# A change to a kernel

A Trainium2 kernel in raw Bass. Each change is traced through the code before it is run; then its result is given, and at the end why.

## The inputs

From the reference program:

~~~python
kernel_name = 'mk_gnn_ffn_d1_gnn_r32_0107b0'
~~~

The reference program's inputs, by name, type and shape:

~~~text
x: float32 [625, 256]
src: int32 [20000]
dst: int32 [20000]
L0_gnn_W0: float32 [512, 256]
L0_gnn_b0: float32 [256]
L0_gnn_W1: float32 [512, 256]
L0_gnn_b1: float32 [256]
L0_gnn_W2: float32 [512, 256]
L0_gnn_b2: float32 [256]
L0_gnn_Wf: float32 [1024, 256]
L0_gnn_bf: float32 [256]
L0_ffn_Wg: float32 [256, 8]
L0_ffn_bg: float32 [8]
L0_ffn_W1: float32 [8, 256, 512]
L0_ffn_b1: float32 [8, 512]
L0_ffn_W2: float32 [8, 512, 256]
L0_ffn_b2: float32 [8, 256]
~~~

## The kernel

This version passes the check below. Parts that the changes do not touch are left out, as marked.

~~~python
import concourse.bass as bass
from concourse import mybir
from contextlib import ExitStack
import numpy as np
NODES = 625
EDGES = 20000
D = 256
LEVELS = 3
EXPERTS = 8
HID = 512
EPS = 1e-5
P = 128
NT = -(-NODES // P)
NPAD = NT * P
LAST = NODES - (NT - 1) * P
KC = D // P
HC = HID // P
EP = 125
ET = EDGES // EP
EH = 2
EQ = ET // EH
assert EP * ET == EDGES and EQ * EH == ET and EQ <= P
CT = 4
CHUNKS = ET // CT
UNROLL = 8
RING = 4
TURNS = CHUNKS // UNROLL
WD = 36
AW = NPAD + WD
MAX_PASSES = -(-NODES // WD)
LOW = 32
BR = LOW + LEVELS + 1
KEY = 1024
assert 2 * CT * EP < 4096
SEGMENTS = [0, 2, 4, TURNS]
SEG_TILES = [[0, 1], [2], [3, 4]]
WARM_DEGREE, WARM_NORM, WARM_GATE, WARM_ROUTE, WARM_GATHER = 10, 12, 4, 10, 24
MAX_TILES = (2 * NODES + EXPERTS * (P - 1)) // P
MIN_PAIRS = -(-2 * NODES // P) // 2
MAX_PAIRS = MAX_TILES // 2
SLOT_TILES = 2 * (MAX_PAIRS + 2)
SPARE = NODES
def build(nc, x, src, dst, W, B, Wf, bf, Wg, bg, W1, b1, W2, b2, out):
    f32, f32r = mybir.dt.float32, mybir.dt.float32r
    bf16, i32, i16, u32 = mybir.dt.bfloat16, mybir.dt.int32, mybir.dt.int16, mybir.dt.uint32
    ALU = mybir.AluOpType
    ACT = mybir.ActivationFunctionType
    AX = mybir.AxisListType
    ds = bass.ds
    ctx = ExitStack()
    with ctx:
        def sb(name, shape, dt, scope=ctx):
            return scope.enter_context(nc.sbuf_tensor(name, shape, dt))
        def sem(name):
            return ctx.enter_context(nc.semaphore(name))
# ... lines 56 to 61 left out
        ident = sb("ident", [P, P], f32)
# ... lines 63 to 67 left out
        std = sb("std", [P, NT], f32)
        rstd = sb("rstd", [P, NT], f32)
        var_eps = sb("var_eps", [P, NT], f32)
        newton = sb("newton", [P, NT], f32)
        iota_lo = sb("iota_lo", [P, P, CT], i16)
        gnn = ExitStack()
        w_stage = sb("w_stage", [P, 3, KC, D], f32, gnn)
        w_hi = sb("w_hi", [P, 2, KC, 3 * D], f32r, gnn)
        w_lo = sb("w_lo", [P, 2, KC, 3 * D], f32r, gnn)
# ... lines 77 to 121 left out
        ffn = ExitStack()
        b1_bc = sb("b1_bc", [P, EXPERTS, HID], f32, ffn)
        b2_bc = sb("b2_bc", [P, EXPERTS, D], f32, ffn)
        xc = sb("xc", [P, NT, D], f32, ffn)
# ... lines 126 to 144 left out
        slot_of = sb("slot_of", [P, 2, NT], f32, ffn)
        slot_i = sb("slot_i", [P, 2, NT], i32, ffn)
        pos_i = sb("pos_i", [P, 2, NT], i32, ffn)
        pos_f = sb("pos_f", [P, 2, NT], f32, ffn)
        slot_1 = sb("slot_1", [P, 2, NT], f32, ffn)
        from_tile = sb("from_tile", [P, 2, SLOT_TILES, NT], f32, ffn)
        in_tile = sb("in_tile", [P, 2, SLOT_TILES, NT], f32, ffn)
        hot_pos = sb("hot_pos", [P, SLOT_TILES, NT], f32, ffn)
        tile_start = sb("tile_start", [P, SLOT_TILES, NT], f32, ffn)
        pair_pos = sb("pair_pos", [P, 2, NT], f32, ffn)
        row_id = sb("row_id", [P, NT], f32, ffn)
        hot_place = sb("hot_place", [P, 2, NT, P], f32r, ffn)
        row_in_tile = sb("row_in_tile", [P, 2, SLOT_TILES, NT], f32r, ffn)
        spare_row = sb("spare_row", [P, 1], f32, ffn)
        unused = sb("unused", [P, SLOT_TILES], f32, ffn)
        row_of = sb("row_of", [P, SLOT_TILES], i32, ffn)
        row_now = sb("row_now", [P, 2], i32, ffn)
        iota_s = sb("iota_s", [P, SLOT_TILES], f32, ffn)
        past = sb("past", [1, SLOT_TILES, EXPERTS], f32, ffn)
        owner = sb("owner", [1, SLOT_TILES + 1], f32, ffn)
        owner_i = sb("owner_i", [1, SLOT_TILES + 1], i32, ffn)
        pairs_i = sb("pairs_i", [1, 2], i32, ffn)
        iota_p = sb("iota_p", [P, P], f32, ffn)
        hot_slot = sb("hot_slot", [P, NT, 2 * P], f32r, ffn)
        xt = sb("xt", [P, KC, 2 * P], f32, ffn)
        h_pre = sb("h_pre", [P, HID], f32, ffn)
        h_act = sb("h_act", [P, HID], f32, ffn)
        h_t = sb("h_t", [P, HC, P], f32, ffn)
        warm = sb("warm", [P, NT], f32, ffn)
        y_sb = sb("y_sb", [P, 2, D], f32, ffn)
        ffn.close()
        bank = [ctx.enter_context(nc.psum_tensor(f"bank{i}", [P, 512], f32)) for i in range(2)]
        cnt_ps = ctx.enter_context(nc.psum_tensor("cnt_ps", [P, 1024], f32))
        bank += [cnt_ps[:, 0:512], cnt_ps[:, 512:1024]]
        bank += [ctx.enter_context(nc.psum_tensor("bank4", [P, 512], f32))]
        g_ps = [ctx.enter_context(nc.psum_tensor(f"g_ps{i}", [P, 512], f32)) for i in range(3)]
        def g_tile(t):
            return g_ps[t // 2][:, (t % 2) * D:(t % 2) * D + D]
# ... lines 183 to 243 left out
        score_ps = sem("score_ps")
        both_ready = sem("both_ready")
        prefix_ps = sem("prefix_ps")
        pair_taken = sem("pair_taken")
        hot_ready = sem("hot_ready")
        gathered = sem("gathered")
        xt_ready = sem("xt_ready")
        up_done = sem("up_done")
        pre_ready = sem("pre_ready")
        act_ready = sem("act_ready")
# ... lines 254 to 258 left out
        row_pairs_ready = sem("row_pairs_ready")
        row_ps = sem("row_ps")
        rows_ready = sem("rows_ready")
        row_taken = sem("row_taken")
        y_scattered = sem("y_scattered")
        y_landed = sem("y_landed")
        all_scattered = sem("all_scattered")
        pool_turn = sem("pool_turn")
        x1_stored = sem("x1_stored")
        block = ctx.enter_context(nc.Block())
        x_rows = x[0:(NT - 1) * P, :].rearrange("(t p) d -> p t d", p=P)
        HALVES = [(0, 3 * P), (3 * P, NPAD)]
        Z_OUT = [(h, c) for h in range(2) for c in range(KC)]
        Z_ORDER = (2, 3, 0, 1)
        def part(i):
            (h, c) = Z_OUT[i]
            return slice(*HALVES[h]), c
        def z_bank(i):
            return bank[i][:, 0:HALVES[Z_OUT[i][0]][1] - HALVES[Z_OUT[i][0]][0]]
        def rdeg_bank(h):
            return (bank[4][:, 0:HALVES[0][1]], g_ps[2][:, D:2 * D])[h]
        YS_ORDER = (3, 4, 0, 1, 2)
        def ys_bank(l, j):
            return bank[(4, 2, 3)[j % 3] if l == 0 else (4, 0, 1)[j % 3]][:, 0:D]
        DVE_ADDS = [(u, slice(0, NPAD)) for u in range(NT - 2)] + [(NT - 2, slice(0, NPAD // 2))]
        POOL_ADDS = [(NT - 1, slice(0, NPAD)), (NT - 2, slice(NPAD // 2, NPAD))]
        def gather_ps():
            return bank[0].rearrange("p (k s) -> p k s", k=KC)
        def pairs(eng):
            return eng.value_load(pairs_i[0:1, 0:1], min_val=MIN_PAIRS, max_val=MAX_PAIRS)
        def odd_tile(eng):
            return eng.value_load(pairs_i[0:1, 1:2], min_val=0, max_val=1)
        def expert_of(eng, s):
            return eng.value_load(owner_i[0:1, ds(s, 1)], min_val=0, max_val=EXPERTS - 1)
        def pane(c):
            return bank[c % 2][:, 0:NT * WD].rearrange("p (n w) -> p n w", n=NT)
        def pass_end(eng):
            return eng.value_load(meta_i[0:1, 0:1], min_val=2, max_val=MAX_PASSES + 1)
        def general(eng):
            return eng.value_load(meta_i[0:1, 1:2], min_val=0, max_val=1)
        def window_start(eng, c):
            return eng.value_load(base_i[0:1, ds(c, 1)], min_val=0, max_val=NPAD)
        @block.sync
        def _(sp):
            sp.dma_start(dst_nat[:], dst.rearrange("(j q e) -> q j e", j=EH, e=EP)).then_inc(edges_in, 16)
            sp.dma_start(src_nat[:], src.rearrange("(j q e) -> q j e", j=EH, e=EP)).then_inc(edges_in, 16)
            sp.dma_start(dst_chunk[:], dst.rearrange("(c e) -> c e", c=CHUNKS)).then_inc(chunks_in, 16)
            sp.wait_ge(x_zeroed, 1)
            sp.dma_start(x_sb[:, 0:NT - 1, :], x_rows).then_inc(x_in, 16)
            sp.dma_start(x_sb[0:LAST, NT - 1, :], x[(NT - 1) * P:NODES, :]).then_inc(x_in, 16)
            sp.wait_ge(b_zeroed, 1)
            for i, b in enumerate(B + [bf]):
                for row in (i, LOW + i):
                    sp.dma_start(b_rows[row:row + 1, :], b.unsqueeze(0)).then_inc(small_in, 16)
            for l in range(LEVELS + 1):
                if l:
                    sp.wait_ge(w_split, l)
                if l < LEVELS:
                    sp.dma_start(w_stage[:, 0:2, :, :],
                                 W[l].rearrange("(h k p) d -> p h k d", h=2, k=KC)).then_inc(w_in[l], 16)
                sp.dma_start(w_stage[:, 2, :, :],
                             Wf[l * D:(l + 1) * D, :].rearrange("(k p) d -> p k d", k=KC)).then_inc(w_in[l], 16)
            sp.dma_start(wg_sb[:], Wg.rearrange("(k p) e -> p k e", k=KC)).then_inc(ffn_w_in, 16)
            sp.dma_start(bg_bc[:], bg.partition_broadcast(P)).then_inc(ffn_w_in, 16)
            for e in range(EXPERTS):
                sp.dma_start(w1_sb[:, e, :, :], W1[e].rearrange("(k p) h -> p k h", k=KC)).then_inc(ffn_w_in, 16)
                sp.dma_start(w2_sb[:, e, :, :], W2[e].rearrange("(k p) d -> p k d", k=HC)).then_inc(ffn_w_in, 16)
            sp.wait_ge(x1_ready, NT)
            sp.dma_start(out[0:(NT - 1) * P, :].rearrange("(t p) d -> p t d", p=P), x1_sb[:, 0:NT - 1, :])\
                .then_inc(x1_stored, 16)
            sp.dma_start(out[(NT - 1) * P:NODES, :], x1_sb[0:LAST, NT - 1, :]).then_inc(x1_stored, 16)
            sp.dma_start(out[SPARE:, :], x1_sb[:, 0, :]).then_inc(x1_stored, 16)
            for e in range(EXPERTS):
                sp.dma_start(b1_bc[:, e, :], b1[e].partition_broadcast(P)).then_inc(ffn_b_in, 16)
            sp.dma_start(b2_bc[:], b2.rearrange("e d -> (e d)").partition_broadcast(P)
                         .rearrange("p (e d) -> p e d", e=EXPERTS)).then_inc(ffn_b_in, 16)
            sp.wait_ge(all_scattered, 1)
        @block.gpsimd
        def _(pool):
            n = [0]
            def chain(ins):
                n[0] += 1
                ins.then_inc(pool_chain, 1)
                pool.wait_ge(pool_chain, n[0])
# ... lines 343 to 362 left out
            pool.tensor_tensor(row_pick[:], ident[0:BR, 0:LEVELS + 1].unsqueeze(2).broadcast_to((BR, LEVELS + 1, P)),
                               ident[0:BR, LOW:LOW + LEVELS + 1].unsqueeze(2).broadcast_to((BR, LEVELS + 1, P)),
                               ALU.add).then_inc(b_ready, 1)
            pool.wait_ge(small_in, 16 * 2 * (LEVELS + 1))
            chain(pool.tensor_copy(b_split[:], b_rows[:]))
# ... lines 368 to 370 left out
            for l in range(LEVELS):
                pool.tensor_tensor(b_level[:, l, :], b_split[:].bitcast(f32),
                                   row_pick[:, l, 0:1].bitcast(f32).broadcast_to((BR, D)), ALU.mult).then_inc(b_ready, 1)
                pool.wait_ge(b_ready, 3 + l)
            def split_weights(l):
                r = l % 2
                pool.wait_ge(w_in[l], 32 if l < LEVELS else 16)
                if l >= 2:
                    pool.wait_ge(z_done if l - 2 < LEVELS else g_done, 4 * (l - 1))
                parts = [(2, w_stage[:, 2, :, :])]
                if l < LEVELS:
                    chain(pool.tensor_tensor(w_stage[:, 0, :, :], w_stage[:, 0, :, :], w_stage[:, 1, :, :], ALU.subtract))
                    parts = [(0, w_stage[:, 1, :, :]), (1, w_stage[:, 0, :, :]), (2, w_stage[:, 2, :, :])]
                for i, part in parts:
                    pool.tensor_copy(w_hi[:, r, :, i * D:(i + 1) * D], part).then_inc(pool_chain, 1)
                    n[0] += 1
                pool.wait_ge(pool_chain, n[0])
                for i, part in parts:
                    pool.tensor_tensor(w_lo[:, r, :, i * D:(i + 1) * D], part,
                                       w_hi[:, r, :, i * D:(i + 1) * D].bitcast(f32), ALU.subtract)\
                        .then_inc(pool_chain, 1)
                    n[0] += 1
                pool.wait_ge(pool_chain, n[0])
                pool.sem_inc(w_split, 1)
# ... lines 395 to 397 left out
            for i, (u, cols) in enumerate(POOL_ADDS):
                pool.tensor_tensor(a_hi[:, u, cols], a_hi[:, u, cols].bitcast(f32), a_f[:, u, cols], ALU.add)\
                    .then_inc(a_added_pool, 1)
                pool.wait_ge(a_added_pool, i + 1)
            for l in range(2, LEVELS + 1):
                split_weights(l)
            pool.wait_ge(x1_ready, NT)
            pool.iota(iota_e[:], pattern=[[0, NT], [1, EXPERTS]], base=0, channel_multiplier=0,
                      allow_small_or_imprecise_dtypes=True).then_inc(ffn_consts, 1)
            pool.iota(node_id[:], pattern=[[P, NT]], base=0, channel_multiplier=1,
                      allow_small_or_imprecise_dtypes=True).then_inc(ffn_consts, 1)
            pool.memset(zeros_e[:], 0.0).then_inc(ffn_consts, 1)
            pool.iota(row_id[:], pattern=[[P, NT]], base=1, channel_multiplier=1,
                      allow_small_or_imprecise_dtypes=True).then_inc(ffn_consts, 1)
            pool.iota(iota_s[:], pattern=[[1, SLOT_TILES]], base=0, channel_multiplier=0,
                      allow_small_or_imprecise_dtypes=True).then_inc(ffn_consts, 1)
            pool.iota(iota_p[:], pattern=[[1, P]], base=1, channel_multiplier=0,
                      allow_small_or_imprecise_dtypes=True).then_inc(ffn_consts, 1)
            pool.iota(tile_start[:], pattern=[[P, SLOT_TILES], [0, NT]], base=0, channel_multiplier=0,
                      allow_small_or_imprecise_dtypes=True).then_inc(ffn_consts, 1)
            pool.iota(spare_row[:], pattern=[[0, 1]], base=SPARE + 1, channel_multiplier=1,
                      allow_small_or_imprecise_dtypes=True).then_inc(ffn_consts, 1)
            pool.sem_inc(y_landed, 2)
            pool.wait_ge(x1_stored, 48)
            pool.wait_ge(rows_ready, 1)
            n_pairs = pairs(pool)
            is_odd = odd_tile(pool)
            pool.tensor_copy(row_now[:], row_of[:, 0:2]).then_inc(row_taken, 1)
            pool.wait_ge(row_taken, 1)
            def scatter(s, h):
                pool.wait_ge(y_ready, s + 2)
                pool.sem_inc(pool_turn, 1)
                pool.indirect_dma_start(
                    out=out, out_offset=bass.IndirectOffsetOnAxis(ap=row_now[:, h:h + 1], axis=0),
                    in_=y_sb[:, h, :], in_offset=None, compute_op=ALU.add).then_inc(y_scattered, 16)
                pool.wait_ge(y_scattered, s * 16 + 16)
                pool.sem_inc(y_landed, 1)
            with pool.Fori(0, n_pairs) as p:
                for h in range(2):
                    scatter(p * 2 + h, h)
                pool.tensor_copy(row_now[:], row_of[:, ds(p * 2 + 2, 2)]).then_inc(row_taken, 1)
                pool.wait_ge(row_taken, p + 2)
            with pool.If(is_odd > 0):
                scatter(n_pairs * 2, 0)
            pool.sem_inc(all_scattered, 1)
        @block.scalar
        def _(act):
            act.wait_ge(var_ready, 1)
            act.activation(std[:], var_eps[:], ACT.Sqrt).then_inc(std_ready, 1)
            for i, (h, c) in enumerate(Z_OUT):
                act.wait_ge(xn_t_done, i + 1)
                a, b = HALVES[h]
                act.copy(ht_f[:, c, a:b], bank[i][:, 0:b - a]).then_inc(h0_copied, 1)
                act.copy(ht_hi[:, c, a:b], bank[i][:, 0:b - a]).then_inc(ht_hi_done, 1)
            def ys_upper(l, j):
                t = j if l == 0 else YS_ORDER[j]
                act.wait_ge(ys_done, l * NT + j + 1)
                if l == 0:
                    act.copy(ys_hi[:, t, :], ys_bank(l, j)).then_inc(ys_hi_done, 1)
                else:
                    act.activation(ys_hi[:, t, :], ys_bank(l, j), ACT.Copy, scale=rdeg_col[:, t:t + 1])\
                        .then_inc(ys_hi_done, 1)
            def write_turn(matrices, turn, g, summed, first):
                for c in range(UNROLL):
                    start = window_start(act, g * UNROLL + c)
                    act.wait_ge(a_written, turn * UNROLL + (c + 2))
                    act.wait_ge(summed, first + (c + 1))
                    act.copy(matrices[c % 2][:, :, ds(start, WD)], pane(c)).then_inc(a_written, 1)
            act.wait_ge(a_zeroed, 2)
            act.wait_ge(base_ready, 1)
# ... lines 468 to 484 left out
            act.wait_ge(cnt_read, 1)
            act.copy(cnt_r[:], cnt_f[0:BR, :]).then_inc(cnt_read, 1)
            for i in Z_ORDER:
                cols, c = part(i)
                act.wait_ge(u0_ready, c + 1)
                act.copy(ut_hi[:, c, cols], ht_f[:, c, cols]).then_inc(ut_hi_done, 1)
            for l in range(LEVELS):
                for j, i in enumerate(Z_ORDER):
# ... lines 493 to 505 left out
                for j, i in enumerate(Z_ORDER):
                    cols, c = part(i)
                    act.wait_ge(ht_f_done, 4 * l + j + 1)
                    act.copy(to[:, c, cols], ht_f[:, c, cols]).then_inc(ht_hi_done, 1)
            act.wait_ge(var_ready, 2)
            act.activation(std[:], var_eps[:], ACT.Sqrt).then_inc(std_ready, 1)
            for i in range(NT):
                act.wait_ge(xc_t_ps, i + 1)
                act.copy(xc_t[:, :, i * P:(i + 1) * P],
                         bank[i % 2][:, 0:D].rearrange("p (k s) -> p k s", k=KC)).then_inc(xc_t_ready, 1)
            act.wait_ge(rstd_ready, 2)
            for t in range(NT):
                act.activation(x2_hi[:, t, :], xc[:, t, :], ACT.Copy, scale=rstd[:, t:t + 1]).then_inc(x2_hi_done, 1)
            act.activation(warm[:], std[:], ACT.Gelu)
            def gathered_x(p):
                act.wait_ge(gathered, p + 1)
                act.copy(xt[:], gather_ps()).then_inc(xt_ready, 1)
            def gelu(s):
                act.wait_ge(pre_ready, s + 1)
                act.activation(h_act[:], h_pre[:], ACT.Gelu).then_inc(act_ready, 1)
            def h_transposed(s):
                act.wait_ge(t_done, s + 1)
                act.copy(h_t[:], bank[2].rearrange("p (k s) -> p k s", k=HC)).then_inc(h_t_ready, 1)
            gathered_x(0)
            gelu(0)
            act.wait_ge(experts_ready, 2)
            n_pairs = pairs(act)
            with act.Fori(0, n_pairs) as p:
                h_transposed(p * 2)
                act.wait_ge(up_done, p * 2 + 2)
                gathered_x(p + 1)
                gelu(p * 2 + 1)
                h_transposed(p * 2 + 1)
                gelu(p * 2 + 2)
            with act.If(odd_tile(act) > 0):
                h_transposed(n_pairs * 2)
        @block.vector
        def _(dve):
            n = [0]
            def mark(ins):
                n[0] += 1
                ins.then_inc(vec, 1)
            def wait_marked():
                dve.wait_ge(vec, n[0])
            def chain(ins):
                mark(ins)
                wait_marked()
            def reciprocal_std(round_):
                dve.wait_ge(std_ready, round_)
                chain(dve.reciprocal(rstd[:], std[:]))
                chain(dve.tensor_tensor(newton[:], rstd[:], rstd[:], ALU.mult))
                chain(dve.tensor_tensor(newton[:], newton[:], var_eps[:], ALU.mult))
                chain(dve.tensor_scalar(newton[:], newton[:], -0.5, 1.5, ALU.mult, ALU.add))
                dve.tensor_tensor(rstd[:], rstd[:], newton[:], ALU.mult).then_inc(rstd_ready, 1)
                dve.wait_ge(rstd_ready, round_)
            dve.wait_ge(edges_in, 32)
# ... lines 562 to 581 left out
            def set_windows():
                dve.tensor_tensor(edge_rel[:, 1, :].rearrange("p (c i) -> p c i", i=CT),
                                  edge_key[:].rearrange("p (c i) -> p c i", i=CT),
                                  span_bc[0:EP, 0, :].unsqueeze(2).broadcast_to((EP, CHUNKS, CT)), ALU.subtract)
                dve.tensor_copy(base_i[:], span_bc[0:1, 0, :]).then_inc(base_ready, 1)
# ... lines 587 to 593 left out
            chain(last)
            dve.tensor_scalar(var_eps[:], mv[:, :, 1], EPS, None, ALU.add).then_inc(var_ready, 1)
            reciprocal_std(1)
            for t in range(NT):
                dve.tensor_scalar(xn[:, t, :], x_sb[:, t, :], mv[:, t, 0:1], rstd[:, t:t + 1],
                                  ALU.subtract, ALU.mult).then_inc(xn_ready, 1)
            def ys_lower(l, j):
                t = j if l == 0 else YS_ORDER[j]
                dve.wait_ge(ys_hi_done, l * NT + j + 1)
                if l == 0:
                    dve.tensor_tensor(ys_lo[:, t, :], ys_bank(l, j), ys_hi[:, t, :].bitcast(f32),
                                      ALU.subtract).then_inc(ys_ready, 1)
                else:
                    dve.scalar_tensor_tensor(ys_lo[:, t, :], ys_bank(l, j), rdeg_col[:, t:t + 1],
                                             ys_hi[:, t, :].bitcast(f32), ALU.mult, ALU.subtract)\
                        .then_inc(ys_ready, 1)
# ... lines 610 to 649 left out
            with dve.If(general(dve) > 0):
                with dve.Fori(1, pass_end(dve)) as v:
# ... lines 652 to 661 left out
                    dve.tensor_scalar(span_bc[:, 0, :], span_bc[:, 0, :], float(WD), float(NPAD),
                                      ALU.add, ALU.min).then_inc(window_moved, 1)
                    dve.wait_ge(window_moved, v)
            dve.wait_ge(a_complete, 1)
# ... lines 666 to 670 left out
            dve.wait_ge(cnt_done, 1)
            dve.tensor_copy(cnt_f[:], cnt_ps[:, 0:NPAD]).then_inc(cnt_read, 1)
            dve.wait_ge(cnt_read, 1)
            dve.wait_ge(h0_copied, 4)
            for c in range(KC):
                dve.tensor_tensor(ht_f[:, c, :], ht_f[:, c, :], cnt_f[:], ALU.mult).then_inc(u0_ready, 1)
            for j, i in enumerate(Z_ORDER):
                cols, c = part(i)
# ... lines 679 to 687 left out
            dve.tensor_tensor(diag[:], rdeg_col[:].unsqueeze(2).broadcast_to((P, NT, P)),
                              ident[:].unsqueeze(1).broadcast_to((P, NT, P)), ALU.mult).then_inc(rdeg_ready, 1)
            for l in range(LEVELS):
                if l == 0:
# ... lines 692 to 694 left out
                for j, i in enumerate(Z_ORDER):
# ... lines 696 to 707 left out
                    dve.scalar_tensor_tensor(ht_f[:, c, cols], z_bank(i), 0.0, rdeg[:, cols],
                                             ALU.max, ALU.mult).then_inc(ht_f_done, 1)
                if l < LEVELS - 1:
                    for j in range(NT):
# ... lines 712 to 718 left out
            G_ORDER = (4, 0, 1, 2, 3)
            for t in G_ORDER:
                same_bank = [u for u in range(NT) if u // 2 == t // 2]
                dve.wait_ge(g_done, max(YS_ORDER.index(u) + 1 for u in same_bank))
                dve.tensor_tensor(x1_sb[:, t, :], g_tile(t), x_sb[:, t, :], ALU.add).then_inc(x1_ready, 1)
                n_x1 = G_ORDER.index(t) + 1
                if n_x1 in (1, 3, NT):
# ... lines 726 to 731 left out
            chain(last)
            dve.tensor_scalar(var_eps[:], mv[:, :, 1], EPS, None, ALU.add).then_inc(var_ready, 1)
            for t in range(NT):
                dve.tensor_scalar(xc[:, t, :], x1_sb[:, t, :], mv[:, t, 0:1], None, ALU.subtract).then_inc(xc_ready, 1)
            reciprocal_std(2)
            dve.wait_ge(xc_ready, NT)
# ... lines 738 to 741 left out
            for t in range(NT):
                dve.wait_ge(x2_hi_done, t + 1)
                dve.scalar_tensor_tensor(x2_lo[:, t, :], xc[:, t, :], rstd[:, t:t + 1], x2_hi[:, t, :].bitcast(f32),
                                         ALU.mult, ALU.subtract).then_inc(x2_lo_done, 1)
            dve.wait_ge(score_ps, 1)
            tokens = (P, NT, EXPERTS)
# ... lines 748 to 794 left out
            wait_marked()
            mark(dve.scalar_tensor_tensor(in_tile[:], from_tile[:], float(P), from_tile[:], ALU.is_le, ALU.mult))
            dve.tensor_copy(owner_i[:], owner[:])
            wait_marked()
            mark(dve.tensor_tensor(hot_pos[:], in_tile[:, 0], in_tile[:, 1], ALU.max))
            dve.tensor_scalar(pos_f[:], pos_i[:], 1.0, None, ALU.add)
            wait_marked()
            def take_pair(p):
                dve.tensor_copy(pair_pos[:], hot_pos[:, ds(p * 2, 2), :]).then_inc(pair_taken, 1)
            def one_hot(p, place):
                for h in range(2):
                    last = dve.tensor_tensor(hot_slot[:, :, h * P:(h + 1) * P],
                                             iota_p[:].unsqueeze(1).broadcast_to((P, NT, P)),
                                             place[:, h, :].unsqueeze(2).broadcast_to((P, NT, P)), ALU.is_equal)
                last.then_inc(hot_ready, 1)
                dve.wait_ge(hot_ready, p + 1)
            def add_b1(s, e):
                dve.wait_ge(up_done, s + 1)
                dve.wait_ge(act_ready, s)
                dve.tensor_tensor(h_pre[:], bank[1][:, :], b1_bc[:, ds(e, 1), :], ALU.add).then_inc(pre_ready, 1)
            def add_b2(s, h, e):
                dve.wait_ge(y_landed, s + 1)
                dve.wait_ge(down_done, s + 1)
                dve.tensor_tensor(y_sb[:, h, :], bank[3][:, 0:D], b2_bc[:, ds(e, 1), :], ALU.add).then_inc(y_ready, 1)
            one_hot(0, hot_pos[:, 0:2, :])
            dve.tensor_single_scalar(pairs_i[:, 0:1], owner_i[:, SLOT_TILES:], 1, ALU.arith_shift_right)\
                .then_inc(experts_ready, 1)
            dve.tensor_single_scalar(pairs_i[:, 1:2], owner_i[:, SLOT_TILES:], 1, ALU.bitwise_and)\
                .then_inc(experts_ready, 1)
            dve.tensor_tensor(hot_place[:].rearrange("p k t m -> p (k t) m"),
                              iota_p[:].unsqueeze(1).broadcast_to((P, 2 * NT, P)),
                              pos_f[:].rearrange("p k t -> p (k t)").unsqueeze(2).broadcast_to((P, 2 * NT, P)),
                              ALU.is_equal)
            def row_of_tile(k):
                return dve.scalar_tensor_tensor(row_in_tile[:, k], in_tile[:, k], 0.0,
                                                row_id[:].unsqueeze(1).broadcast_to((P, SLOT_TILES, NT)),
                                                ALU.is_gt, ALU.mult)
            row_of_tile(0)
            row_of_tile(1).then_inc(row_pairs_ready, 1)
            dve.wait_ge(gathered, 1)
            one_hot(1, hot_pos[:, 2:4, :])
            dve.wait_ge(experts_ready, 2)
            dve.wait_ge(ffn_b_in, 16 * (EXPERTS + 1))
            e = expert_of(dve, 0)
            dve.wait_ge(up_done, 1)
            dve.tensor_tensor(h_pre[:], bank[1][:, :], b1_bc[:, ds(e, 1), :], ALU.add).then_inc(pre_ready, 1)
            dve.wait_ge(row_ps, 1)
            rows_1 = bank[4][:, 0:SLOT_TILES]
            chain(dve.tensor_scalar(unused[:], rows_1, 0.0, spare_row[:], ALU.is_equal, ALU.mult))
            dve.scalar_tensor_tensor(row_of[:], rows_1, -1.0, unused[:], ALU.add, ALU.add).then_inc(rows_ready, 1)
            dve.sem_inc(y_ready, 1)
            n_pairs = pairs(dve)
            with dve.Fori(0, n_pairs) as p:
                a, b = p * 2, p * 2 + 1
                e_b = expert_of(dve, b)
                e_a = expert_of(dve, a)
                add_b1(b, e_b)
                take_pair(p + 2)
                dve.wait_ge(gathered, p + 2)
                dve.wait_ge(pair_taken, p + 1)
                one_hot(p + 2, pair_pos)
                add_b2(a, 0, e_a)
                add_b1(b + 1, expert_of(dve, b + 1))
                add_b2(b, 1, e_b)
            with dve.If(odd_tile(dve) > 0):
                s = n_pairs * 2
                add_b2(s, 0, expert_of(dve, s))
        @block.tensor
        def _(pe):
            def exact3(out_, lhs, rhs, first, last):
                (lh, ll), (rh, rl) = lhs, rhs
                pe.matmul(out_, lh, rh, start=first, stop=False, skip_group_check=True)
                pe.matmul(out_, lh, rl, start=False, stop=False, skip_group_check=True)
                return pe.matmul(out_, ll, rh, start=False, stop=last, skip_group_check=True)
            def keep_busy(n, free=3):
                for _ in range(n):
                    pe.matmul(bank[free][:, 0:P], ident[:], ident[:], start=True, stop=True)
# ... lines 872 to 893 left out
            def ys_product(l, j):
                t = j if l == 0 else YS_ORDER[j]
                r, cols, o = l % 2, slice(t * P, (t + 1) * P), ys_bank(l, j)
                (hi, lo) = (ht_hi, ht_lo) if l == 0 else (ut_hi, ut_lo)
                for k in range(KC):
                    last = exact3(o, (hi[:, k, cols], lo[:, k, cols]),
                                  (w_hi[:, r, k, 0:D], w_lo[:, r, k, 0:D]), k == 0, k == KC - 1)
                last.then_inc(ys_done, 1)
            def g_product(l, t, hi=ht_hi, lo=ht_lo):
                r, cols = l % 2, slice(t * P, (t + 1) * P)
                for k in range(KC):
                    last = exact3(g_tile(t), (hi[:, k, cols], lo[:, k, cols]),
                                  (w_hi[:, r, k, 2 * D:], w_lo[:, r, k, 2 * D:]), False,
                                  l == LEVELS and k == KC - 1)
                return last
            pe.wait_ge(b_ready, 2)
            for t in range(NT):
                pe.matmul(g_tile(t), row_pick[:, LEVELS, :], b_split[:], start=t % 2 == 0, stop=False,
                          skip_group_check=True)
            def sum_turn(turn, g, add_to=None):
                for c in range(UNROLL):
                    if add_to is not None:
# ... lines 916 to 956 left out
            def degrees(ones, a_t):
                for u in range(NT):
                    pe.wait_ge(a_added, min(u + 1, NT - 1))
                    if u >= NT - 2:
                        pe.wait_ge(a_added_pool, 2)
                    for cols in parts:
                        last = pe.matmul(cnt_ps[:, cols], ones, a_t[:, u, cols], start=u == 0, stop=u == NT - 1,
                                         skip_group_check=True)
                last.then_inc(cnt_done, 1)
# ... lines 966 to 969 left out
            def gathered_sum(l, i, y_parts, a_t, first, last):
                cols, c = part(i)
                m = slice(c * P, (c + 1) * P)
                for u in range(NT):
                    for y in y_parts:
                        step = pe.matmul(z_bank(i), y[:, u, m], a_t[:, u, cols],
                                         start=first and u == 0 and y is y_parts[0],
                                         stop=last and u == NT - 1 and y is y_parts[-1], skip_group_check=True)
                if last:
                    step.then_inc(z_done, 1)
            def own_part(l, i, bias, cnt, first, last):
                cols, c = part(i)
                m = slice(c * P, (c + 1) * P)
                pe.matmul(z_bank(i), bias[:, l, m], cnt[:, cols], start=first, stop=False, skip_group_check=True)
                for k in range(KC):
                    step = exact3(z_bank(i), (w_hi[:, l % 2, k, D + c * P:D + (c + 1) * P],
                                              w_lo[:, l % 2, k, D + c * P:D + (c + 1) * P]),
                                  (ut_hi[:, k, cols], ut_lo[:, k, cols]), False, last and k == KC - 1)
                if last and c == KC - 1:
                    step.then_inc(z_done, KC)
            def add_h(l):
                pe.wait_ge(ht_ready, 4 * (l + 1))
                for t in range(NT):
                    step = g_product(l, t)
                step.then_inc(g_added, 1)
# ... lines 995 to 1076 left out
                last = pe.matmul(total, ones_bf[:], both_bf[:, t, :], start=False, stop=t == NT - 1,
                                 skip_group_check=True)
            last.then_inc(prefix_ps, 1)
            def gather(p):
                pe.wait_ge(hot_ready, p + 1)
                for k in range(KC):
                    o = bank[0][:, k * 2 * P:(k + 1) * 2 * P]
                    for t in range(NT):
                        pe.matmul(o, x2_hi[:, t, k * P:(k + 1) * P], hot_slot[:, t, :], start=t == 0 and k == 0,
                                  stop=False, skip_group_check=True)
                        last = pe.matmul(o, x2_lo[:, t, k * P:(k + 1) * P], hot_slot[:, t, :], start=False,
                                         stop=t == NT - 1, skip_group_check=True)
                last.then_inc(gathered, 1)
            def up(h, e):
                for k in range(KC):
                    last = pe.matmul(bank[1][:, :], xt[:, k, h * P:(h + 1) * P], w1_sb[:, ds(e, 1), k, :],
                                     start=k == 0, stop=k == KC - 1)
                last.then_inc(up_done, 1)
            def transpose_h(s):
                pe.wait_ge(act_ready, s + 1)
                for k in range(HC):
                    last = pe.transpose(bank[2][:, k * P:(k + 1) * P], h_act[:, k * P:(k + 1) * P], ident[:])
                last.then_inc(t_done, 1)
            def down(s, e):
                pe.wait_ge(y_ready, s + 1)
                pe.wait_ge(h_t_ready, s + 1)
                for k in range(HC):
                    last = pe.matmul(bank[3][:, 0:D], h_t[:, k, :], w2_sb[:, ds(e, 1), k, :], start=k == 0,
                                     stop=k == HC - 1)
                last.then_inc(down_done, 1)
            keep_busy(WARM_GATHER)
            pe.wait_ge(x2_lo_done, NT)
            gather(0)
            pe.wait_ge(row_pairs_ready, 1)
            for k in range(2):
                for t in range(NT):
                    last = pe.matmul(bank[4][:, 0:SLOT_TILES], hot_place[:, k, t, :], row_in_tile[:, k, :, t],
                                     start=k == 0 and t == 0, stop=k == 1 and t == NT - 1)
            last.then_inc(row_ps, 1)
            pe.wait_ge(experts_ready, 2)
            e = expert_of(pe, 0)
            pe.wait_ge(xt_ready, 1)
            up(0, e)
            n_pairs = pairs(pe)
            with pe.Fori(0, n_pairs) as p:
                a, b = p * 2, p * 2 + 1
                gather(p + 1)
                e_a = expert_of(pe, a)
                transpose_h(a)
                e_b = expert_of(pe, b)
                up(1, e_b)
                e_next = expert_of(pe, b + 1)
                down(a, e_a)
                transpose_h(b)
                pe.wait_ge(xt_ready, p + 2)
                up(0, e_next)
                down(b, e_b)
            with pe.If(odd_tile(pe) > 0):
                s = n_pairs * 2
                transpose_h(s)
                down(s, expert_of(pe, s))
_INS = ["x", "src", "dst"] + [f"L0_gnn_{n}" for n in ("W0", "b0", "W1", "b1", "W2", "b2", "Wf", "bf")] \
    + [f"L0_ffn_{n}" for n in ("Wg", "bg", "W1", "b1", "W2", "b2")]
def kernel(**inputs):
    import concourse.bacc as bacc
    from concourse.bass_utils import run_bass_kernel_spmd
    nc = bacc.Bacc("TRN2", target_bir_lowering=False, num_devices=1)
    arrays, ap = {}, {}
    for name in _INS:
        a = np.ascontiguousarray(inputs[name])
        arrays[f"in_{name}"] = a
        ap[name] = nc.dram_tensor(f"in_{name}", a.shape, mybir.dt.from_np(a.dtype), kind="ExternalInput").ap()
    out = nc.dram_tensor("out_rows", (SPARE + P, D), mybir.dt.float32, kind="ExternalOutput").ap()
# ... lines 1150 to 1156 left out
~~~

## The check

Each version is built for the chip and then run in the instruction-level simulator with its race detector on. The run must end, and the outputs must be finite and agree with the reference within bounds. A version can fail by a data race, a semaphore race, a deadlock, NaN or inf, wrong values, a read of memory that it has not written, or a refusal by the build. The simulator fills memory that was never written with NaN and refuses most reads of bytes that still belong to an earlier tile.

## Change 1, to the kernel above

~~~diff
--- before.py
+++ after.py
@@ -40,6 +40,8 @@
 MAX_PAIRS = MAX_TILES // 2
 SLOT_TILES = 2 * (MAX_PAIRS + 2)
 SPARE = NODES
+SCRATCH = NPAD + P
+assert SPARE + P <= SCRATCH
 def build(nc, x, src, dst, W, B, Wf, bf, Wg, bg, W1, b1, W2, b2, out):
     f32, f32r = mybir.dt.float32, mybir.dt.float32r
     bf16, i32, i16, u32 = mybir.dt.bfloat16, mybir.dt.int32, mybir.dt.int16, mybir.dt.uint32
@@ -70,6 +72,8 @@
         var_eps = sb("var_eps", [P, NT], f32)
         newton = sb("newton", [P, NT], f32)
         iota_lo = sb("iota_lo", [P, P, CT], i16)
+        x2_rows = nc.dram_tensor("x2_rows", (SCRATCH, D), f32, kind="Internal").ap()
+        y_odd = nc.dram_tensor("y_odd", (SCRATCH, D), f32, kind="Internal").ap()
         gnn = ExitStack()
         w_stage = sb("w_stage", [P, 3, KC, D], f32, gnn)
         w_hi = sb("w_hi", [P, 2, KC, 3 * D], f32r, gnn)
@@ -151,14 +155,12 @@
         in_tile = sb("in_tile", [P, 2, SLOT_TILES, NT], f32, ffn)
         hot_pos = sb("hot_pos", [P, SLOT_TILES, NT], f32, ffn)
         tile_start = sb("tile_start", [P, SLOT_TILES, NT], f32, ffn)
-        pair_pos = sb("pair_pos", [P, 2, NT], f32, ffn)
         row_id = sb("row_id", [P, NT], f32, ffn)
         hot_place = sb("hot_place", [P, 2, NT, P], f32r, ffn)
         row_in_tile = sb("row_in_tile", [P, 2, SLOT_TILES, NT], f32r, ffn)
         spare_row = sb("spare_row", [P, 1], f32, ffn)
         unused = sb("unused", [P, SLOT_TILES], f32, ffn)
         row_of = sb("row_of", [P, SLOT_TILES], i32, ffn)
-        row_now = sb("row_now", [P, 2], i32, ffn)
         iota_s = sb("iota_s", [P, SLOT_TILES], f32, ffn)
         past = sb("past", [1, SLOT_TILES, EXPERTS], f32, ffn)
         owner = sb("owner", [1, SLOT_TILES + 1], f32, ffn)
@@ -166,6 +168,10 @@
         pairs_i = sb("pairs_i", [1, 2], i32, ffn)
         iota_p = sb("iota_p", [P, P], f32, ffn)
         hot_slot = sb("hot_slot", [P, NT, 2 * P], f32r, ffn)
+        x2_f = sb("x2_f", [P, NT, D], f32, ffn)
+        xg = sb("xg", [P, 2, D], f32, ffn)
+        row_put = sb("row_put", [P, 2], i32, ffn)
+        row_get = sb("row_get", [P, 2], i32, ffn)
         xt = sb("xt", [P, KC, 2 * P], f32, ffn)
         h_pre = sb("h_pre", [P, HID], f32, ffn)
         h_act = sb("h_act", [P, HID], f32, ffn)
@@ -244,9 +250,19 @@
         score_ps = sem("score_ps")
         both_ready = sem("both_ready")
         prefix_ps = sem("prefix_ps")
-        pair_taken = sem("pair_taken")
         hot_ready = sem("hot_ready")
         gathered = sem("gathered")
+        odd_zeroed = sem("odd_zeroed")
+        zeros_ready = sem("zeros_ready")
+        x2_f_done = sem("x2_f_done")
+        x2_stored = sem("x2_stored")
+        get_taken = sem("get_taken")
+        put_taken = sem("put_taken")
+        x_gathered = [sem(f"x_gathered{h}") for h in range(2)]
+        x_t_done = sem("x_t_done")
+        scattered = [sem(f"scattered{h}") for h in range(2)]
+        y_free = [sem(f"y_free{h}") for h in range(2)]
+        odd_added = sem("odd_added")
         xt_ready = sem("xt_ready")
         up_done = sem("up_done")
         pre_ready = sem("pre_ready")
@@ -259,9 +275,6 @@
         row_pairs_ready = sem("row_pairs_ready")
         row_ps = sem("row_ps")
         rows_ready = sem("rows_ready")
-        row_taken = sem("row_taken")
-        y_scattered = sem("y_scattered")
-        y_landed = sem("y_landed")
         all_scattered = sem("all_scattered")
         pool_turn = sem("pool_turn")
         x1_stored = sem("x1_stored")
@@ -328,6 +341,9 @@
                 .then_inc(x1_stored, 16)
             sp.dma_start(out[(NT - 1) * P:NODES, :], x1_sb[0:LAST, NT - 1, :]).then_inc(x1_stored, 16)
             sp.dma_start(out[SPARE:, :], x1_sb[:, 0, :]).then_inc(x1_stored, 16)
+            sp.wait_ge(zeros_ready, 1)
+            sp.dma_start(y_odd.rearrange("(p r) d -> p r d", p=P),
+                         xg[:, 0:1, :].broadcast_to((P, SCRATCH // P, D))).then_inc(odd_zeroed, 16)
             for e in range(EXPERTS):
                 sp.dma_start(b1_bc[:, e, :], b1[e].partition_broadcast(P)).then_inc(ffn_b_in, 16)
             sp.dma_start(b2_bc[:], b2.rearrange("e d -> (e d)").partition_broadcast(P)
@@ -402,6 +418,7 @@
             for l in range(2, LEVELS + 1):
                 split_weights(l)
             pool.wait_ge(x1_ready, NT)
+            pool.memset(xg[:], 0.0).then_inc(zeros_ready, 1)
             pool.iota(iota_e[:], pattern=[[0, NT], [1, EXPERTS]], base=0, channel_multiplier=0,
                       allow_small_or_imprecise_dtypes=True).then_inc(ffn_consts, 1)
             pool.iota(node_id[:], pattern=[[P, NT]], base=0, channel_multiplier=1,
@@ -417,28 +434,67 @@
                       allow_small_or_imprecise_dtypes=True).then_inc(ffn_consts, 1)
             pool.iota(spare_row[:], pattern=[[0, 1]], base=SPARE + 1, channel_multiplier=1,
                       allow_small_or_imprecise_dtypes=True).then_inc(ffn_consts, 1)
-            pool.sem_inc(y_landed, 2)
+            pool.wait_ge(rows_ready, 1)
+            pool.tensor_copy(row_get[:], row_of[:, 2:4]).then_inc(get_taken, 1)
+            pool.wait_ge(x2_stored, 32)
+            pool.wait_ge(odd_zeroed, 16)
+            pool.wait_ge(get_taken, 1)
+            def gather(h):
+                pool.sem_inc(pool_turn, 1)
+                pool.indirect_dma_start(
+                    out=xg[:, h, :], out_offset=None, in_=x2_rows,
+                    in_offset=bass.IndirectOffsetOnAxis(ap=row_get[:, h:h + 1], axis=0)).then_inc(x_gathered[h], 16)
+            for h in range(2):
+                gather(h)
             pool.wait_ge(x1_stored, 48)
-            pool.wait_ge(rows_ready, 1)
+            for h in range(2):
+                pool.sem_inc(y_free[h], 1)
             n_pairs = pairs(pool)
             is_odd = odd_tile(pool)
-            pool.tensor_copy(row_now[:], row_of[:, 0:2]).then_inc(row_taken, 1)
-            pool.wait_ge(row_taken, 1)
-            def scatter(s, h):
+            def scatter(p, h):
+                s = p * 2 + h
+                pool.tensor_copy(row_put[:, h:h + 1], row_of[:, ds(s, 1)]).then_inc(put_taken, 1)
+                pool.wait_ge(put_taken, s + 1)
                 pool.wait_ge(y_ready, s + 2)
                 pool.sem_inc(pool_turn, 1)
                 pool.indirect_dma_start(
-                    out=out, out_offset=bass.IndirectOffsetOnAxis(ap=row_now[:, h:h + 1], axis=0),
-                    in_=y_sb[:, h, :], in_offset=None, compute_op=ALU.add).then_inc(y_scattered, 16)
-                pool.wait_ge(y_scattered, s * 16 + 16)
-                pool.sem_inc(y_landed, 1)
-            with pool.Fori(0, n_pairs) as p:
+                    out=(out, y_odd)[h], out_offset=bass.IndirectOffsetOnAxis(ap=row_put[:, h:h + 1], axis=0),
+                    in_=y_sb[:, h, :], in_offset=None, compute_op=ALU.add).then_inc(scattered[h], 16)
+            def landed(p, h):
+                pool.wait_ge(scattered[h], p * 16)
+                pool.sem_inc(y_free[h], 1)
+            def get_rows(p):
                 for h in range(2):
-                    scatter(p * 2 + h, h)
-                pool.tensor_copy(row_now[:], row_of[:, ds(p * 2 + 2, 2)]).then_inc(row_taken, 1)
-                pool.wait_ge(row_taken, p + 2)
+                    pool.wait_ge(x_gathered[h], p * 16 + 16)
+                pool.tensor_copy(row_get[:], row_of[:, ds(p * 2 + 4, 2)]).then_inc(get_taken, 1)
+                pool.wait_ge(get_taken, p + 2)
+                pool.wait_ge(x_t_done, p * 2 + 1)
+                gather(0)
+            scatter(0, 0)
+            get_rows(0)
+            scatter(0, 1)
+            pool.wait_ge(x_t_done, 2)
+            gather(1)
+            with pool.Fori(1, n_pairs) as p:
+                landed(p, 0)
+                scatter(p, 0)
+                get_rows(p)
+                landed(p, 1)
+                scatter(p, 1)
+                pool.wait_ge(x_t_done, p * 2 + 2)
+                gather(1)
             with pool.If(is_odd > 0):
-                scatter(n_pairs * 2, 0)
+                landed(n_pairs, 0)
+                scatter(n_pairs, 0)
+                pool.wait_ge(scattered[0], n_pairs * 16 + 16)
+            pool.wait_ge(scattered[0], n_pairs * 16)
+            pool.wait_ge(scattered[1], n_pairs * 16)
+            for h in range(2):
+                pool.wait_ge(x_gathered[h], n_pairs * 16 + 16)
+            pool.sem_inc(pool_turn, 1)
+            pool.dma_start(out[0:NPAD, :], y_odd[0:NPAD, :], accum_op=ALU.add, max_dma_last_dim=4096)\
+                .then_inc(odd_added, 16)
+            pool.wait_ge(odd_added, 16)
             pool.sem_inc(all_scattered, 1)
         @block.scalar
         def _(act):
@@ -516,27 +572,33 @@
             act.wait_ge(rstd_ready, 2)
             for t in range(NT):
                 act.activation(x2_hi[:, t, :], xc[:, t, :], ACT.Copy, scale=rstd[:, t:t + 1]).then_inc(x2_hi_done, 1)
+            for t in range(NT):
+                act.activation(x2_f[:, t, :], xc[:, t, :], ACT.Copy, scale=rstd[:, t:t + 1]).then_inc(x2_f_done, 1)
+            act.wait_ge(x2_f_done, NT)
+            act.dma_start(x2_rows[0:NPAD, :].rearrange("(t p) d -> p t d", p=P), x2_f[:]).then_inc(x2_stored, 16)
+            act.dma_start(x2_rows[NPAD:, :], x2_f[:, 0, :]).then_inc(x2_stored, 16)
             act.activation(warm[:], std[:], ACT.Gelu)
-            def gathered_x(p):
-                act.wait_ge(gathered, p + 1)
-                act.copy(xt[:], gather_ps()).then_inc(xt_ready, 1)
+            def x_transposed(s, h):
+                act.wait_ge(x_t_done, s - 1)
+                act.copy(xt[:, :, h * P:(h + 1) * P], bank[0][:, 0:D].rearrange("p (k s) -> p k s", k=KC))\
+                    .then_inc(xt_ready, 1)
             def gelu(s):
                 act.wait_ge(pre_ready, s + 1)
                 act.activation(h_act[:], h_pre[:], ACT.Gelu).then_inc(act_ready, 1)
             def h_transposed(s):
                 act.wait_ge(t_done, s + 1)
                 act.copy(h_t[:], bank[2].rearrange("p (k s) -> p k s", k=HC)).then_inc(h_t_ready, 1)
-            gathered_x(0)
+            act.wait_ge(gathered, 1)
+            act.copy(xt[:], gather_ps()).then_inc(xt_ready, 2)
             gelu(0)
             act.wait_ge(experts_ready, 2)
             n_pairs = pairs(act)
             with act.Fori(0, n_pairs) as p:
-                h_transposed(p * 2)
-                act.wait_ge(up_done, p * 2 + 2)
-                gathered_x(p + 1)
-                gelu(p * 2 + 1)
-                h_transposed(p * 2 + 1)
-                gelu(p * 2 + 2)
+                for h in range(2):
+                    s = p * 2 + h
+                    h_transposed(s)
+                    x_transposed(s + 2, h)
+                    gelu(s + 1)
             with act.If(odd_tile(act) > 0):
                 h_transposed(n_pairs * 2)
         @block.vector
@@ -799,28 +861,25 @@
             mark(dve.tensor_tensor(hot_pos[:], in_tile[:, 0], in_tile[:, 1], ALU.max))
             dve.tensor_scalar(pos_f[:], pos_i[:], 1.0, None, ALU.add)
             wait_marked()
-            def take_pair(p):
-                dve.tensor_copy(pair_pos[:], hot_pos[:, ds(p * 2, 2), :]).then_inc(pair_taken, 1)
-            def one_hot(p, place):
+            def one_hot(place):
                 for h in range(2):
                     last = dve.tensor_tensor(hot_slot[:, :, h * P:(h + 1) * P],
                                              iota_p[:].unsqueeze(1).broadcast_to((P, NT, P)),
                                              place[:, h, :].unsqueeze(2).broadcast_to((P, NT, P)), ALU.is_equal)
                 last.then_inc(hot_ready, 1)
-                dve.wait_ge(hot_ready, p + 1)
             def add_b1(s, e):
                 dve.wait_ge(up_done, s + 1)
                 dve.wait_ge(act_ready, s)
                 dve.tensor_tensor(h_pre[:], bank[1][:, :], b1_bc[:, ds(e, 1), :], ALU.add).then_inc(pre_ready, 1)
             def add_b2(s, h, e):
-                dve.wait_ge(y_landed, s + 1)
                 dve.wait_ge(down_done, s + 1)
                 dve.tensor_tensor(y_sb[:, h, :], bank[3][:, 0:D], b2_bc[:, ds(e, 1), :], ALU.add).then_inc(y_ready, 1)
-            one_hot(0, hot_pos[:, 0:2, :])
+            one_hot(hot_pos[:, 0:2, :])
             dve.tensor_single_scalar(pairs_i[:, 0:1], owner_i[:, SLOT_TILES:], 1, ALU.arith_shift_right)\
                 .then_inc(experts_ready, 1)
             dve.tensor_single_scalar(pairs_i[:, 1:2], owner_i[:, SLOT_TILES:], 1, ALU.bitwise_and)\
                 .then_inc(experts_ready, 1)
+            dve.wait_ge(hot_ready, 1)
             dve.tensor_tensor(hot_place[:].rearrange("p k t m -> p (k t) m"),
                               iota_p[:].unsqueeze(1).broadcast_to((P, 2 * NT, P)),
                               pos_f[:].rearrange("p k t -> p (k t)").unsqueeze(2).broadcast_to((P, 2 * NT, P)),
@@ -831,17 +890,15 @@
                                                 ALU.is_gt, ALU.mult)
             row_of_tile(0)
             row_of_tile(1).then_inc(row_pairs_ready, 1)
-            dve.wait_ge(gathered, 1)
-            one_hot(1, hot_pos[:, 2:4, :])
+            dve.wait_ge(row_ps, 1)
+            rows_1 = bank[4][:, 0:SLOT_TILES]
+            chain(dve.tensor_scalar(unused[:], rows_1, 0.0, spare_row[:], ALU.is_equal, ALU.mult))
+            dve.scalar_tensor_tensor(row_of[:], rows_1, -1.0, unused[:], ALU.add, ALU.add).then_inc(rows_ready, 1)
             dve.wait_ge(experts_ready, 2)
             dve.wait_ge(ffn_b_in, 16 * (EXPERTS + 1))
             e = expert_of(dve, 0)
             dve.wait_ge(up_done, 1)
             dve.tensor_tensor(h_pre[:], bank[1][:, :], b1_bc[:, ds(e, 1), :], ALU.add).then_inc(pre_ready, 1)
-            dve.wait_ge(row_ps, 1)
-            rows_1 = bank[4][:, 0:SLOT_TILES]
-            chain(dve.tensor_scalar(unused[:], rows_1, 0.0, spare_row[:], ALU.is_equal, ALU.mult))
-            dve.scalar_tensor_tensor(row_of[:], rows_1, -1.0, unused[:], ALU.add, ALU.add).then_inc(rows_ready, 1)
             dve.sem_inc(y_ready, 1)
             n_pairs = pairs(dve)
             with dve.Fori(0, n_pairs) as p:
@@ -849,15 +906,14 @@
                 e_b = expert_of(dve, b)
                 e_a = expert_of(dve, a)
                 add_b1(b, e_b)
-                take_pair(p + 2)
-                dve.wait_ge(gathered, p + 2)
-                dve.wait_ge(pair_taken, p + 1)
-                one_hot(p + 2, pair_pos)
+                dve.wait_ge(y_free[0], p + 1)
                 add_b2(a, 0, e_a)
                 add_b1(b + 1, expert_of(dve, b + 1))
+                dve.wait_ge(y_free[1], p + 1)
                 add_b2(b, 1, e_b)
             with dve.If(odd_tile(dve) > 0):
                 s = n_pairs * 2
+                dve.wait_ge(y_free[0], n_pairs + 1)
                 add_b2(s, 0, expert_of(dve, s))
         @block.tensor
         def _(pe):
@@ -1077,8 +1133,8 @@
                 last = pe.matmul(total, ones_bf[:], both_bf[:, t, :], start=False, stop=t == NT - 1,
                                  skip_group_check=True)
             last.then_inc(prefix_ps, 1)
-            def gather(p):
-                pe.wait_ge(hot_ready, p + 1)
+            def gather():
+                pe.wait_ge(hot_ready, 1)
                 for k in range(KC):
                     o = bank[0][:, k * 2 * P:(k + 1) * 2 * P]
                     for t in range(NT):
@@ -1092,6 +1148,11 @@
                     last = pe.matmul(bank[1][:, :], xt[:, k, h * P:(h + 1) * P], w1_sb[:, ds(e, 1), k, :],
                                      start=k == 0, stop=k == KC - 1)
                 last.then_inc(up_done, 1)
+            def transpose_x(p, h):
+                pe.wait_ge(x_gathered[h], p * 16 + 16)
+                for k in range(KC):
+                    last = pe.transpose(bank[0][:, k * P:(k + 1) * P], xg[:, h, k * P:(k + 1) * P], ident[:])
+                last.then_inc(x_t_done, 1)
             def transpose_h(s):
                 pe.wait_ge(act_ready, s + 1)
                 for k in range(HC):
@@ -1106,7 +1167,7 @@
                 last.then_inc(down_done, 1)
             keep_busy(WARM_GATHER)
             pe.wait_ge(x2_lo_done, NT)
-            gather(0)
+            gather()
             pe.wait_ge(row_pairs_ready, 1)
             for k in range(2):
                 for t in range(NT):
@@ -1120,16 +1181,18 @@
             n_pairs = pairs(pe)
             with pe.Fori(0, n_pairs) as p:
                 a, b = p * 2, p * 2 + 1
-                gather(p + 1)
                 e_a = expert_of(pe, a)
+                e_b = expert_of(pe, b)
                 transpose_h(a)
-                e_b = expert_of(pe, b)
+                pe.wait_ge(xt_ready, b + 1)
                 up(1, e_b)
+                transpose_x(p, 0)
                 e_next = expert_of(pe, b + 1)
                 down(a, e_a)
                 transpose_h(b)
-                pe.wait_ge(xt_ready, p + 2)
+                pe.wait_ge(xt_ready, b + 2)
                 up(0, e_next)
+                transpose_x(p, 1)
                 down(b, e_b)
             with pe.If(odd_tile(pe) > 0):
                 s = n_pairs * 2
~~~

### Trace

1. The hunks in order.
   - Constants: SCRATCH = 640 + 128 = 768, with an assert that 625 + 128 = 753 <= 768.
   - DRAM: `x2_rows` and `y_odd`, both (768, 256).
   - SBUF: `pair_pos` and `row_now` go; `x2_f`, `xg`, `row_put`, `row_get` come (about 7 KB a partition).
   - Semaphores: four go and thirteen come, two each for `x_gathered`, `scattered`, `y_free`.
   - SP: `y_odd` is zeroed from `xg`.
   - Pool: memset of `xg`, row gathers, scatters alternating between `out` and `y_odd`, and a closing accumulate.
   - ACT: writes `x2_f`, stores `x2_rows`, and copies `xt` by halves from bank 0.
   - DVE: one `one_hot` only; `row_of` is made earlier; `y_free` replaces `y_landed`.
   - PE: a single `gather()`, then `transpose_x` in the loop.

2. Constants: MAX_TILES = 2266 // 128 = 17, MAX_PAIRS = 8, MIN_PAIRS = 5, SLOT_TILES = 20. The last index read is `ds(p * 2 + 4, 2)` at p = 7: columns 18 and 19. In bounds.

3. Are the gathered rows all written? An unused slot gives SPARE + partition, at most 752. `x2_rows[0:NPAD]` receives 640 rows and `x2_rows[NPAD:]` the other 128, both from `x2_f`. ACT waits `x2_f_done` at NT before the DMAs, and Pool waits `x2_stored` at 32, the full sum of two DMAs. Every row exists before a gather.

4. `y_odd`: the view `(p r) d` with r = 6 covers 768 rows. SP reads `xg[:, 0:1, :]` after `zeros_ready`; Pool waits `odd_zeroed` 16 before its first gather overwrites `xg`, and scatters come later still. Both the overwrite of `xg` and the accumulate into `y_odd` are ordered after the zeroing.

5. New buffers over old scopes: `xg` is written after `pool.wait_ge(x1_ready, NT)`, the point where other `ffn` constants are written. `x2_f` is written beside `x2_hi`, much later. The total of SBUF cannot be formed, because many allocations are left out.

6. Early DVE: `one_hot` writes `hot_slot` once, so no later writer needs the removed `gathered` wait. `row_of` now follows `row_ps`; PE posts that after `gather()` and `row_pairs_ready`, neither of which needs anything later in DVE's program. `rows_ready` then releases Pool. `ffn_consts` still receives the same eight increments, since the new memset counts on `zeros_ready`.

7. First trip on PE and ACT. The initial copy puts 2 on `xt_ready`; an increment larger than one also stands in the untouched line `step.then_inc(z_done, KC)`.
   - Trip 0: `up(1)` waits 2, `transpose_x(0, 0)` waits `x_gathered[0]` 16, and `x_t_done` becomes 1.
   - ACT at s = 0 calls `x_transposed(2, 0)`, waits 1, copies half 0; `xt_ready` is 3.
   - PE `up(0)` waits b + 2 = 3. Then `transpose_x(0, 1)` gives `x_t_done` 2, ACT at s = 1 waits 2, and `xt_ready` is 4.
   - Trip 1: `up(1)` waits 4.

8. Can bank 0 be written while ACT reads it? `transpose_x(p, 1)` follows a wait for 2p + 3, which is ACT's half 0 copy. `transpose_x(p + 1, 0)` follows a wait for 2p + 4, its half 1 copy. The first transpose follows the initial copy. Can `xt` be overwritten while read? Half 0 is copied after `x_t_done` 2p + 1, and that transpose follows `up(0)` and `up(1)`; the Trainium skill's TensorE page says matmuls complete in program order. Half 1 likewise. No conflict.

9. Banks 1, 2 and 3. `up(1)` follows `transpose_h(a)`, whose `act_ready` proves DVE has read bank 1; `up(0)` follows `transpose_h(b)`. `transpose_h(b)` follows `down(a)`, which waits `h_t_ready`, so bank 2 was read. `down(b)` waits `y_ready` b + 1, so bank 3 was read by `add_b2(a)`. The removed `up_done` wait on ACT protected `xt`, which `x_t_done` now does.

10. Pool's gathers. Initially both halves fetch tiles 2 and 3: `x_gathered` 16. `get_rows(0)` waits 16 on both, so `row_get` is free, copies columns 4:6, waits `get_taken` 2, then `x_t_done` 1 before rewriting `xg[:, 0]`. `gather(1)` waits `x_t_done` 2. At p = 3: waits of 64, `get_taken` 5, `x_t_done` 7 and 8. At the last p = n - 1 each half reaches 16n + 16, which the tail waits for. At most one gather per semaphore is in flight, so intermediate counts from two DMAs cannot mix.

11. Scatters. `put_taken` is s + 1 in the order 0, 1, 2 and on. `y_ready` starts at 1, so tile s waits s + 2. Scatter (p, h) waits `scattered[h]` at 16p through `landed`, so `row_put[:, h]` and the target are quiet before reuse. The even and odd streams may overlap in time, but hit different DRAM tensors. Within one scatter, spare rows are distinct by partition. The accumulate warning on the DMA page (another write of the same bytes is lost) is therefore met.

12. `y_free`: 1 at the start, p + 1 after `landed(p, h)`. DVE waits p + 1 before `add_b2`. With an odd tile, `landed(n_pairs, 0)` gives n + 1, which DVE waits for. All increments come from Pool.

13. Is there a cycle? In trip p Pool stops at `y_ready` 2p + 2, which needs `down(a)`, which follows `transpose_x(p, 0)`, fed by a gather issued in the previous trip. `get_rows(p)` then needs only that transpose. `landed(p, 1)` needs the previous odd scatter. `scatter(p, 1)` needs `add_b2(b)`, behind `add_b1(b + 1)`, which needs `up(0)` and `gelu(b)`; `gelu(b)` sits on ACT after `x_transposed(2p + 2, 0)`, already fed. `down(b)` needs `transpose_x(p, 1)`, whose gather was issued at the end of trip p - 1. No step looks ahead, so the loop drains.

14. Closing add: Pool waits both `scattered` totals (with 16n + 16 for an odd tile) before `out[0:NPAD, :]` += `y_odd[0:NPAD, :]`. Row 639 is inside both tensors. An accumulating DMA belongs on Pool, as it is issued. A doubt remains over `max_dma_last_dim=4096`: the DMA page gives 2048 as the maximum element count of the accumulate unit, and if the argument counts fp32 elements the pieces would be larger. The Trainium skill does not say what the argument counts, so this stays a small open risk of a refusal.

15. Values: `x2_f` is the same product whose parts fed the old gather; fp32 transposes against `ident` use fp32 on both sides. Each token's even contributions go to `out`, odd ones to `y_odd`, and the sum is formed once.

16. Weighed up, no ordering, count or bounds fault appeared. The riskiest new access is the gather into `xg[:, h, :]` while PE transposes it, closed by `pool.wait_ge(x_t_done, ...)`. What remains is the accumulate's piece size and the unseen SBUF total. The forecast is a pass.

Verdict before the run: it passes the check (chance of passing: 83 in 100).

### Result

The version passed the check. It also gave the right result on a Trainium2 chip.

## Why change 1 passed

A near version failed with a data race:

~~~text
RaceCondition: Single-core race (core 0)
READ(pos_f) without proper synchronization with prior op WRITE(pos_f) which is DVE instruction #227, but this READ is only synchronized with DVE instructions through #226.
Prior Instruction I-1822 : DVE TensorScalarPtr out=[dt.float32@pos_f_set:[[10, 128], [1, 10]]] in=[dt.int32@pos_i_set:[[10, 128], [1, 10]], 1] op0=AluOpType.add reverse0=False op1=AluOpType.bypass reverse1=False apply_transpose=False is_tensor_scalar_addr=False is_scalar_tensor_tensor=False is_tensor_tensor_scan=False negate_second_output=False 
[cut]
~~~

From that version to this one (the hunks that bear on the fault; 6 others are left out):

~~~diff
--- before.py
+++ after.py
@@ -863,4 +880,5 @@
             dve.tensor_single_scalar(pairs_i[:, 1:2], owner_i[:, SLOT_TILES:], 1, ALU.bitwise_and)\
                 .then_inc(experts_ready, 1)
+            dve.wait_ge(hot_ready, 1)
             dve.tensor_tensor(hot_place[:].rearrange("p k t m -> p (k t) m"),
                               iota_p[:].unsqueeze(1).broadcast_to((P, 2 * NT, P)),
~~~

The easiest place to break is a removed wait. In the kernel before change 1, `one_hot` ended with `dve.wait_ge(hot_ready, p + 1)`. That wait also covered `pos_f`: the `dve.tensor_scalar(pos_f[:], ...)` before it carries no increment, and the following `wait_marked()` reaches only the earlier `hot_pos` mark. Change 1 drops the wait from `one_hot`, yet `hot_place` still reads `pos_f` on the same engine.

The added `dve.wait_ge(hot_ready, 1)`, just before `hot_place`, restores the cover. `hot_ready` is raised by the second of the two compares in `one_hot`, both issued after the `pos_f` write on DVE, a strict FIFO queue by the Trainium skill's TensorE page. The only `one_hot` call now supplies exactly that 1.

The near version lacks that line. Its message names both sides: WRITE(pos_f) is DVE instruction #227, and the READ is synchronized only through #226. #226 is likely the marked `hot_pos` write and the reader likely the `hot_place` compare; the print is cut. The message decides it, and the Trainium skill's VectorE page supports it: DRAIN does not make a same-engine read-after-write safe. Whether this pair would go stale on a chip was not run.

The trace in hindsight. Steps 7 to 13, which run the semaphore counts through the loop, carry the forecast. They leave out the risk shown by the near version: step 6 considers the removed `gathered` wait but not the wait taken out of `one_hot`, and never names `pos_f` or `dve.wait_ge(hot_ready, 1)`.

Step 1 is false in "thirteen come": the added declarations make fourteen semaphores, eight single and three pairs. Step 13 is too narrow in "needs only that transpose": `get_rows(p)` also waits for `x_gathered[1]` at 16p + 16. That gather has been issued by then, so the step's conclusion stands.

The pass settles step 14's doubt about `max_dma_last_dim=4096` as used here: the build accepts it and the chip result was right. It also settles the SBUF total that step 5 could not form because allocations are left out.

To carry over. When a change removes a wait from a VectorE helper, list every earlier unmarked write on that engine which the wait also covered, and find the line that now orders each with its later reader.
